# Finer accumulator hand-over between VectorE and TensorE, and a new placement of the top-k mask steps and the down-projection split in the MLP phase

A Trainium2 kernel in raw Bass, reviewed for correctness before it was run.

## The reference

~~~python
import numpy as np
import jax
import jax.numpy as jnp
def _softmax(x, axis=-1):
    return jax.nn.softmax(x, axis=axis)
def _gelu(x):
    return jax.nn.gelu(x, approximate=True)
def _silu(x):
    return jax.nn.silu(x)
def _sigmoid(x):
    return jax.nn.sigmoid(x)
def _layernorm(x, axis=-1, eps=1e-05):
    m = jnp.mean(x, axis=axis, keepdims=True)
    v = jnp.var(x, axis=axis, keepdims=True)
    return (x - m) / jnp.sqrt(v + eps)
def _scatter_add(tgt, idx, src, axis=0):
    return tgt.at[idx].add(src)
def _segment_sum(src, seg, n):
    return jax.ops.segment_sum(src, seg, n)
kernel_name = 'mk_hybrid_d1_jaxref_r8_9882a5'
def setup_inputs(seed: int=0):
    np.random.seed(seed)
    _w = jnp.asarray
    def _L0_attn_a_setup():
        import jax, jax.numpy as jnp
        import numpy as np
        import math
        B, L, D, H = (32, 64, 512, 32)
        HD = D // H
        key = jax.random.key(seed)
        ks = jax.random.split(key, 9)
        s = 1.0 / math.sqrt(D)
        return {'x': jax.random.normal(ks[0], (B, L, D), jnp.float32), 'Wq': jax.random.normal(ks[1], (D, D), jnp.float32) * s, 'bq': jax.random.normal(ks[2], (D,), jnp.float32) * s, 'Wk': jax.random.normal(ks[3], (D, D), jnp.float32) * s, 'bk': jax.random.normal(ks[4], (D,), jnp.float32) * s, 'Wv': jax.random.normal(ks[5], (D, D), jnp.float32) * s, 'bv': jax.random.normal(ks[6], (D,), jnp.float32) * s, 'Wo': jax.random.normal(ks[7], (D, D), jnp.float32) * s, 'bo': jax.random.normal(ks[8], (D,), jnp.float32) * s}
    _L0_attn_a_in = _L0_attn_a_setup()
    def _L0_attn_b_setup():
        import jax, jax.numpy as jnp
        import numpy as np
        K_FACTOR = 0.5
        key = jax.random.key(seed)
        k1, k2, k3, k4 = jax.random.split(key, 4)
        B, S, H, I = (1, 256, 512, 1376)
        x = jax.random.normal(k1, (B, S, H), dtype=jnp.float32)
        w_gate = jax.random.normal(k2, (I, H), dtype=jnp.float32) * 0.02
        w_up = jax.random.normal(k3, (I, H), dtype=jnp.float32) * 0.02
        w_down = jax.random.normal(k4, (H, I), dtype=jnp.float32) * 0.02
        return {'x': x, 'w_gate': w_gate, 'w_up': w_up, 'w_down': w_down}
    _L0_attn_b_in = _L0_attn_b_setup()
    def _L0_ffn_setup():
        import jax, jax.numpy as jnp
        import numpy as np
        GROUP_SIZE = 128
        def dequantize(imatrix, scales, zeros, group_size, out_dtype):
            rs = jnp.repeat(scales, group_size, axis=0)
            rz = jnp.repeat(zeros, group_size, axis=0)
            return ((imatrix.astype(rs.dtype) - rz.astype(rs.dtype)) * rs).astype(out_dtype)
        key = jax.random.key(seed)
        ks = jax.random.split(key, 10)
        H, I, G = (512, 1792, GROUP_SIZE)
        B, S = (4, 256)
        x = jax.random.normal(ks[0], (B, S, H), dtype=jnp.float32)
        gate_w = jax.random.randint(ks[1], (H, I), 0, 16, dtype=jnp.int32)
        gate_z = jax.random.randint(ks[2], (H // G, I), 0, 16, dtype=jnp.int32)
        gate_s = jax.random.uniform(ks[3], (H // G, I), dtype=jnp.float32) * 0.01
        up_w = jax.random.randint(ks[4], (H, I), 0, 16, dtype=jnp.int32)
        up_z = jax.random.randint(ks[5], (H // G, I), 0, 16, dtype=jnp.int32)
        up_s = jax.random.uniform(ks[6], (H // G, I), dtype=jnp.float32) * 0.01
        down_w = jax.random.randint(ks[7], (I, H), 0, 16, dtype=jnp.int32)
        down_z = jax.random.randint(ks[8], (I // G, H), 0, 16, dtype=jnp.int32)
        down_s = jax.random.uniform(ks[9], (I // G, H), dtype=jnp.float32) * 0.01
        return {'x': x, 'gate_w': gate_w, 'gate_z': gate_z, 'gate_s': gate_s, 'up_w': up_w, 'up_z': up_z, 'up_s': up_s, 'down_w': down_w, 'down_z': down_z, 'down_s': down_s}
    _L0_ffn_in = _L0_ffn_setup()
    _d = {'L0_attn_a_x': _L0_attn_a_in['x'], 'L0_attn_a_Wq': _L0_attn_a_in['Wq'], 'L0_attn_a_bq': _L0_attn_a_in['bq'], 'L0_attn_a_Wk': _L0_attn_a_in['Wk'], 'L0_attn_a_bk': _L0_attn_a_in['bk'], 'L0_attn_a_Wv': _L0_attn_a_in['Wv'], 'L0_attn_a_bv': _L0_attn_a_in['bv'], 'L0_attn_a_Wo': _L0_attn_a_in['Wo'], 'L0_attn_a_bo': _L0_attn_a_in['bo'], 'L0_attn_b_w_gate': _L0_attn_b_in['w_gate'], 'L0_attn_b_w_up': _L0_attn_b_in['w_up'], 'L0_attn_b_w_down': _L0_attn_b_in['w_down'], 'L0_ffn_gate_w': _L0_ffn_in['gate_w'], 'L0_ffn_gate_z': _L0_ffn_in['gate_z'], 'L0_ffn_gate_s': _L0_ffn_in['gate_s'], 'L0_ffn_up_w': _L0_ffn_in['up_w'], 'L0_ffn_up_z': _L0_ffn_in['up_z'], 'L0_ffn_up_s': _L0_ffn_in['up_s'], 'L0_ffn_down_w': _L0_ffn_in['down_w'], 'L0_ffn_down_z': _L0_ffn_in['down_z'], 'L0_ffn_down_s': _L0_ffn_in['down_s']}
    _x0 = _d['L0_attn_a_x']
    _d['L0_attn_a_x'] = jax.random.normal(jax.random.fold_in(jax.random.key(seed), 1), (2, 1024, 512), dtype=_x0.dtype)
    del _x0
    return _d
def reference(L0_attn_a_x, L0_attn_a_Wq, L0_attn_a_bq, L0_attn_a_Wk, L0_attn_a_bk, L0_attn_a_Wv, L0_attn_a_bv, L0_attn_a_Wo, L0_attn_a_bo, L0_attn_b_w_gate, L0_attn_b_w_up, L0_attn_b_w_down, L0_ffn_gate_w, L0_ffn_gate_z, L0_ffn_gate_s, L0_ffn_up_w, L0_ffn_up_z, L0_ffn_up_s, L0_ffn_down_w, L0_ffn_down_z, L0_ffn_down_s):
    def _L0_attn_a_ref(x, Wq, bq, Wk, bk, Wv, bv, Wo, bo):
        import jax, jax.numpy as jnp
        import numpy as np
        import math
        B, L, D, H = (32, 64, 512, 32)
        HD = D // H
        b, l, d = x.shape
        h, hd = (H, HD)
        q = (x @ Wq.T + bq).reshape(b, l, h, hd).transpose(0, 2, 1, 3)
        k = (x @ Wk.T + bk).reshape(b, l, h, hd).transpose(0, 2, 1, 3)
        v = (x @ Wv.T + bv).reshape(b, l, h, hd).transpose(0, 2, 1, 3)
        scores = jnp.einsum('bhqd,bhkd->bhqk', q, k) / math.sqrt(hd)
        causal = jnp.tril(jnp.ones((l, l), bool))
        scores = jnp.where(causal, scores, -jnp.inf)
        att = jax.nn.softmax(scores, axis=-1)
        out = jnp.einsum('bhqk,bhkd->bhqd', att, v)
        out = out.transpose(0, 2, 1, 3).reshape(b, l, d)
        return out @ Wo.T + bo
    def _L0_attn_b_ref(x, w_gate, w_up, w_down):
        import jax, jax.numpy as jnp
        import numpy as np
        K_FACTOR = 0.5
        s = jax.nn.silu(jnp.einsum('bsh,ih->bsi', x, w_gate))
        B, S, I = s.shape
        k = int(K_FACTOR * I)
        _, idx = jax.lax.top_k(-jnp.abs(s), k)
        flat = s.reshape(B * S, I)
        rows = jnp.arange(B * S)[:, None]
        flat = flat.at[rows, idx.reshape(B * S, k)].set(0.0)
        s = flat.reshape(B, S, I)
        s = s * jnp.einsum('bsh,ih->bsi', x, w_up)
        return jnp.einsum('bsi,hi->bsh', s, w_down)
    def _L0_ffn_ref(x, gate_w, gate_z, gate_s, up_w, up_z, up_s, down_w, down_z, down_s):
        import jax, jax.numpy as jnp
        import numpy as np
        GROUP_SIZE = 128
        def dequantize(imatrix, scales, zeros, group_size, out_dtype):
            rs = jnp.repeat(scales, group_size, axis=0)
            rz = jnp.repeat(zeros, group_size, axis=0)
            return ((imatrix.astype(rs.dtype) - rz.astype(rs.dtype)) * rs).astype(out_dtype)
        dt = x.dtype
        gate_proj = dequantize(gate_w, gate_s, gate_z, GROUP_SIZE, dt)
        up_proj = dequantize(up_w, up_s, up_z, GROUP_SIZE, dt)
        down_proj = dequantize(down_w, down_s, down_z, GROUP_SIZE, dt)
        gate = jax.nn.silu(jnp.dot(x, gate_proj))
        up = jnp.dot(x, up_proj)
        return jnp.dot(gate * up, down_proj)
    x = L0_attn_a_x
    x = x + _L0_attn_a_ref(_layernorm(x, axis=-1), L0_attn_a_Wq, L0_attn_a_bq, L0_attn_a_Wk, L0_attn_a_bk, L0_attn_a_Wv, L0_attn_a_bv, L0_attn_a_Wo, L0_attn_a_bo)
    x = x + _L0_ffn_ref(_layernorm(x, axis=-1), L0_ffn_gate_w, L0_ffn_gate_z, L0_ffn_gate_s, L0_ffn_up_w, L0_ffn_up_z, L0_ffn_up_s, L0_ffn_down_w, L0_ffn_down_z, L0_ffn_down_s)
    x = x + _L0_attn_b_ref(_layernorm(x, axis=-1), L0_attn_b_w_gate, L0_attn_b_w_up, L0_attn_b_w_down)
    x = x + _L0_ffn_ref(_layernorm(x, axis=-1), L0_ffn_gate_w, L0_ffn_gate_z, L0_ffn_gate_s, L0_ffn_up_w, L0_ffn_up_z, L0_ffn_up_s, L0_ffn_down_w, L0_ffn_down_z, L0_ffn_down_s)
    return x
_drawn_inputs = setup_inputs
def setup_inputs(seed=0):
    import zlib
    import numpy as np
    out = dict(_drawn_inputs(seed))
    spreads = {}
    factors = {'L0_attn_a_bq': 8.0, 'L0_attn_a_bk': 8.0}
    for name, (base, spread) in spreads.items():
        noise = np.random.default_rng([zlib.crc32(name.encode()), seed]).standard_normal(out[name].shape)
        drawn = base * np.exp(spread * noise) if base else spread * noise
        out[name] = jnp.asarray(drawn.astype(out[name].dtype))
    for name, factor in factors.items():
        out[name] = (out[name] * factor).astype(out[name].dtype)
    return out
~~~

## The kernel before

This version passed the check below.

Parts that the change does not touch are left out, as marked.

~~~python
import concourse.bass as bass
from concourse import mybir
from contextlib import ExitStack
F32 = mybir.dt.float32
F16 = mybir.dt.float16
BF16 = mybir.dt.bfloat16
I32 = mybir.dt.int32
ALU = mybir.AluOpType
ACT = mybir.ActivationFunctionType
AX = mybir.AxisListType
P = 128
B, L, D = 2, 1024, 512
NTOK = B * L
H, HD = 32, 16
KB = D // P
I_FFN = 1792
JB = I_FFN // P
I_TK = 1376
TKC = 4
TKW = I_TK // TKC
TKB = -(-I_TK // P)
KZERO = int(0.5 * I_TK)
EPS = 1e-5
XS = 2.0 ** 11
WS = 2.0 ** 10
QS = 4.0
OS = 2.0 ** 6
HS = 2.0 ** 4
ONES = QS * QS
MASKED = -1.0e30
SCALE = 0.25 / (QS * QS)
# ... lines 32 to 47 left out
def first_then_loop(eng, n, peeled=1):
    for i in range(min(peeled, n)):
        yield i
    if n > peeled:
# ... lines 52 to 55 left out
def build(nc, x, WqT, bq, WkT, bk, WvT, bv, WoT, bo, wgT, wuT, wdT,
          gate_w, gate_z, gate_s, up_w, up_z, up_s, down_w, down_z, down_s, out):
    dram = lambda name, shape, dt: nc.dram_tensor(name, shape, dt, kind="Internal").ap()
# ... lines 59 to 64 left out
    with ExitStack() as keep:
        sbk = lambda n, s, d: keep.enter_context(nc.sbuf_tensor(n, s, d))
# ... lines 67 to 73 left out
        X = sbk("X", [P, NTOK // P, D], F32)
        phase_output(nc, x, WoT, bo, ident, o_scr, X)
        phase_mlp(nc, ident, w_gate, w_up, w_down, wgu_scr, wd_scr, X, out)
def phase_project(nc, x, WqT, bq, WkT, bk, WvT, bv,
                  gate_w, gate_z, gate_s, up_w, up_z, up_s, ident, w_gate, w_up, q_scr, k_scr, v_scr):
    NCH, TPC = 4, 4
    CW = NTOK // NCH
    SPC = 2 * KB + TPC
    QK_SLOTS = 2 * KB
    with ExitStack() as ctx:
        sb = lambda n, s, d: ctx.enter_context(nc.sbuf_tensor(n, s, d))
        pb = lambda n, s, d: ctx.enter_context(nc.psum_tensor(n, s, d))
        sem = lambda n: ctx.enter_context(nc.semaphore(n))
# ... lines 87 to 101 left out
        PW = I_FFN // 2
# ... lines 103 to 144 left out
        NPIECE = len(pieces)
        SLOTS = NCH * SPC
# ... lines 147 to 149 left out
        RSTD_AT, XN_AT = 2, 4
# ... lines 151 to 369 left out
def phase_attend(nc, ident, q_scr, k_scr, v_scr, o_scr, down_w, down_z, down_s, w_down, wgT, wuT, wdT, wgu_scr, wd_scr):
    QH = 4
    NQ = B * H // QH
    GPB = H // QH
    QR = QH * HD
    NB = L // P
    KR = 4 * HD
    BANK = 512
    units1 = []
    for qb in range(NB):
        for k0 in range(0, (qb + 1) * P, BANK):
            w = min(BANK, (qb + 1) * P - k0)
            n = 1 << (min(BANK // w, QH).bit_length() - 1)
            units1 += [(j, j + n, qb, k0, w) for j in range(0, QH, n)]
    N1 = len(units1)
# ... lines 385 to 391 left out
    HALF = NB // 2
    assert N1 % 2 == 0 and N2 % 2 == 0
    with ExitStack() as ctx:
        sb = lambda n, s, d: ctx.enter_context(nc.sbuf_tensor(n, s, d))
        pb = lambda n, s, d: ctx.enter_context(nc.psum_tensor(n, s, d))
        sem = lambda n: ctx.enter_context(nc.semaphore(n))
        Q = [sb(f"Q{i}", [KR + 1, QH, L], F16) for i in range(2)]
        K = [sb(f"K{i}", [KR + 1, QH, L], F16) for i in range(2)]
        V = [sb(f"V{i}", [P, NB, QR], F32) for i in range(2)]
# ... lines 401 to 418 left out
        JH, DW = JB // 2, D // 4
# ... lines 420 to 456 left out
        for j in range(TKB):
            rows = min(P, I_TK - j * P)
            tk_pieces.append((rows, D, wdT[j * P:j * P + rows, :],
                              [(wd_scr[j, 0:rows, p, :], lambda t, p=p, rows=rows: t[0:rows, p, 0:D]) for p in range(2)]))
        NTK = len(tk_pieces)
        block = ctx.enter_context(nc.Block())
        QK_DMAS = 16 * 7
# ... lines 464 to 597 left out
        def _(pe):
            pe.wait_ge(cst, 4)
            pe.wait_ge(one_in[0], 32)
            def maxima_unit(n, h, i, u):
# ... lines 602 to 608 left out
                for j in range(j0, j1):
                    o = s1[u % 2][:, (j - j0) * w:(j - j0 + 1) * w]
                    mm = nc.tensor.matmul(o, Q[i][:, j, qb * P:(qb + 1) * P], K[i][:, j, k0:k0 + w],
                                          start=True, stop=not diag)
                    if diag:
                        mm = nc.tensor.matmul(o[:, w - P:w], identb[:, :], mask_q[:, :], start=False, stop=True)
# ... lines 615 to 619 left out
            def shifted_unit(n, h, i, u):
# ... lines 621 to 625 left out
                for j in range(j0, j1):
                    o0 = (j - j0) * L // (j1 - j0)
                    for c in range(0, L - q0, BANK):
                        w = min(BANK, L - q0 - c)
                        mm = nc.tensor.matmul(s2[u % 2][:, o0 + c:o0 + c + w], K[i][:, j, q0:q0 + P],
                                              Q[i][:, j, q0 + c:q0 + c + w], start=True, stop=c > 0)
# ... lines 632 to 653 left out
            def slot(n, h, i, first=False, last=False):
                hn = h + 1 if i else h
                for kind, a, b in order:
                    if kind == "shifted":
                        shifted_unit(n, h, i, a)
                    elif kind == "products":
                        products(n, i, a, b)
                    elif kind == "products before" and not first:
                        products(n - 1, 1 - i, a, b)
                    elif kind == "output before" and not first:
                        output_transpose(n - 1)
                    elif kind == "maxima" and not last:
                        maxima_unit(n + 1, hn, 1 - i, a)
                    elif kind == "maxima end" and not last:
                        maxima_transpose(n + 1)
            for u in range(N1):
# ... lines 670 to 680 left out
        def _(act):
# ... lines 682 to 694 left out
            def slot(n, first=False):
                for kind, a, b in order:
                    if kind == "shifted":
                        exp(n, a)
                    elif kind == "products before" and not first:
                        copy_out(n - 1)
            slot(0, first=True)
# ... lines 702 to 705 left out
        def _(dve):
# ... lines 707 to 732 left out
            def slot(n, h, i, first=False):
                hn = h + 1 if i else h
                for kind, a, b in order:
                    if kind == "maxima":
                        maxima(n + 1, hn, 1 - i, a)
                    elif kind == "output before" and not first:
                        divide(n - 1, h if i else h - 1, 1 - i)
                    elif kind == "maxima end":
# ... lines 741 to 747 left out
def attend_order(units1, units2, NB, QH, BANK):
    HOP = 80
    LEAD = 300
    NS = 3
    L = NB * P
# ... lines 753 to 755 left out
    for _slot in range(NS):
# ... lines 757 to 764 left out
        while rest or shifted or maxima:
# ... lines 766 to 769 left out
            if shifted:
                kb = units2[shifted[0][1]][2]
                if (kb < 2 or kb - 2 in multiplied) and (kb == 0 or not rest or rest[0][0] == "products"):
                    t = max(bank2[n2 % 2], row_in if shifted[0][1] == 0 else 0)
                    able.append((max(pe, t), 1 if act < pe + LEAD else 4, shifted))
            if rest:
# ... lines 776 to 780 left out
                elif kb in exps:
                    able.append((max(pe, exps[kb], divided), 2, rest))
            start, _rank, queue = min(able, key=lambda c: (c[0], c[1]))
            kind, a, b = item = queue.pop(0)
            order.append(item)
# ... lines 786 to 821 left out
def phase_output(nc, x, WoT, bo, ident, o_scr, X):
    NT = NTOK // P
    with ExitStack() as ctx:
        sb = lambda n, s, d: ctx.enter_context(nc.sbuf_tensor(n, s, d))
        pb = lambda n, s, d: ctx.enter_context(nc.psum_tensor(n, s, d))
        sem = lambda n: ctx.enter_context(nc.semaphore(n))
# ... lines 828 to 911 left out
        def _(dve):
# ... lines 913 to 920 left out
            def add(t, i):
                wait(dve, mm_ok, t + 1)
                wait(dve, xb_ok, t + 1)
                xt = X[:, bass.ds(t, 1), :] if not isinstance(t, int) else X[:, t:t + 1, :]
                xt = xt.rearrange("p o d -> p (o d)")
                nc.vector.scalar_tensor_tensor(out=xt, in0=pmm[i][:, :], scalar=1.0 / (OS * WS), in1=xt,
# ... lines 927 to 936 left out
def phase_mlp(nc, ident, w_gate, w_up, w_down, wgu_scr, wd_scr, X, out):
    TPC = 2
    NC = NTOK // P // TPC
    CW = TPC * P
    NBITS = 31
    UNSCALE = 1.0 / (XS * WS)
    GU = TKC * TPC
    DB = 3
    DG = -(-TKB // DB)
    DU = TPC * DG
    RING = 4
    assert 2 * KZERO == I_TK
    ROWS_LAST = I_TK - (TKB - 1) * P
    JJ = JB // 2
    JJ2 = len(F2_BITS)
    with ExitStack() as ctx:
        sb = lambda n, s, d: ctx.enter_context(nc.sbuf_tensor(n, s, d))
        pb = lambda n, s, d: ctx.enter_context(nc.psum_tensor(n, s, d))
        sem = lambda n: ctx.enter_context(nc.semaphore(n))
# ... lines 956 to 969 left out
        T = sb("T", [P, TPC], I32)
        TF = T[:, :].bitcast(F32)
# ... lines 972 to 1048 left out
        dn_ok = sem("dn_ok")
        xa_ok = sem("xa_ok")
        ring_in = [sem(f"ring_in{i}") for i in range(RING)]
        gm_ok = sem("gm_ok")
# ... lines 1053 to 1071 left out
        def _(sp):
# ... lines 1073 to 1075 left out
            def load_g(k):
                for f in range(2 * TKC):
                    c, m, s = f // 2, f % 2, f % RING
                    if f < RING:
                        wait_held(sp, regs, (dm_ok, DU * (k - 1) + DG + f + 1))
                    else:
                        wait_held(sp, regs, (gm_ok, GU * k + TPC * (c - 1)))
                    sp.dma_start(ring[:, s, 0:2 * KB * TKW], wgu_scr[m, c].rearrange("p a k w -> p (a k w)")
                                 ).then_inc(ring_in[s], 16)
            def load_d(k):
                for d in range(DG):
                    wait_held(sp, regs, (gm_ok, GU * k + TPC * (3 + d // 2)))
                    full = min(DB, TKB - 1 - DB * d)
                    sp.dma_start(ring[:, d, 0:full * 2 * D].rearrange("p (j w) -> p j w", j=full),
                                 wd_scr[DB * d:DB * d + full].rearrange("j p a d -> p j (a d)")).then_inc(ring_in[d], 16)
# ... lines 1091 to 1093 left out
            def store(k, users):
                wait_held(sp, regs, (xa_ok, TPC * users))
                sp.dma_start(out[bass.ds(k * CW, CW), :].rearrange("(t p) d -> p t d", p=P),
                             X[:, bass.ds(k * TPC, TPC), :]).then_inc(o_st, 16)
# ... lines 1098 to 1100 left out
            with sp.Fori(1, NC - 1) as k:
                load_d(k)
                store(k - 1, 3 * k + 2)
                load_g(k + 1)
            load_d(NC - 1)
            store(NC - 2, 3 * (NC - 1) + 1)
            store(NC - 1, 3 * NC)
            sp.wait_ge(o_st, 16 * NC)
        @block.gpsimd
        def _(pool):
            nc.gpsimd.memset(neghalf[:, :], -0.5).then_inc(half_ok, 1)
            pool.wait_ge(half_ok, 1)
            def mask(k, t):
                wait(pool, f_ok, FIN * k + FIN_KEPT[t])
                nc.gpsimd.tensor_tensor(pp[:, t, :], pp[:, t, :], kept[:, :], ALU.mult).then_inc(hm_ok, 1)
            def ffn(f, k=None, plan=(), fin=(), norm_of=None):
                for jj, _bits in ffn_pairs(pool, plan):
                    for i in range(2):
                        wait(pool, hh_ok, JB * f + 2 * jj + i + 1)
                        nc.gpsimd.tensor_tensor(hT[i][:, 1, :], h[i][:, :], hT[i][:, 0, :], ALU.subtract
                                                ).then_inc(hl_ok, 1)
                    if norm_of and is_first(jj):
                        norm_of[0].on_pool(pool, norm_of[1])
                    for t in range(TPC):
                        if fin and isinstance(jj, int) and jj == JJ - 3 + 2 * t:
                            mask(k, t)
            n1.on_pool(pool, 0)
            for b in range(NBITS):
                i = NBITS - 1 - b
                nc.gpsimd.memset(pow2[:, i:i + 1], float(2 ** b)).then_inc(cst, 1)
                nc.gpsimd.memset(nextb[:, i:i + 1], 2 ** (b - 1) if b else 0).then_inc(cst, 1)
            ffn(0)
            n1.on_pool(pool, 1)
            ng.on_pool(pool, 0)
            for k in steps(pool):
                _before, plan1, plan2, _between, fin = search_plan(k)
                if not is_last(k):
                    ffn(f1_at(k)[0], k, plan1)
                if is_first(k):
                    ng.on_pool(pool, k + 1)
                else:
                    ffn(f2_at(k)[0], k, plan2, fin, norm_of=None if is_last(k) else (ng, k + 1))
                if not fin:
                    for t in range(TPC):
                        mask(k, t)
                n2.on_pool(pool, k)
                if not is_late(k):
                    n1.on_pool(pool, k + 2)
            ffn(2 * NC - 1)
        @block.tensor
        def _(pe):
            def ffn(norm, c, f, u, g_done, norm_of=None, tail=None):
                wait(pe, norm.lo_ok, TPC * (c + 1))
                def block_of(j, i):
                    wait(pe, h_ok, JB * f + j - 1)
                    if is_first(j - i):
                        wait(pe, gp_ok, GU * g_done - 1 + i)
                    for w, bank in ((w_gate, ga[i]), (w_up, ub[i])):
                        ops = [(a, k, b) for k in range(KB) for a, b in ((0, 0), (0, 1), (1, 0))]
                        for n, (a, k, b) in enumerate(ops):
                            m = nc.tensor.matmul(bank[:, 0:CW], w[:, a, k, bass.ds(j * P, P)], norm.xT[:, b, k, :],
                                                 start=(n == 0), stop=(n == len(ops) - 1))
                    m.then_inc(gu_ok, 1)
                def down(j, i, start=False, stop=False):
                    pe.wait_ge(hl_ok, JB * f + j + 1)
                    if start:
                        wait(pe, xa_ok, TPC * u)
                    for t in range(TPC):
                        for a, b in ((0, 0), (0, 1), (1, 0)):
                            m = nc.tensor.matmul(acc[t][:, :], hT[i][:, a, t * P:(t + 1) * P],
                                                 w_down[:, b, bass.ds(j, 1), :].rearrange("p o d -> p (o d)"),
                                                 start=(start and a == 0 and b == 0), stop=(stop and a == 1))
                    m.then_inc(dn_ok, 1)
                for jj in first_then_loop(pe, JJ, 3 if norm_of else 2):
                    for i in range(2):
                        block_of(2 * jj + i, i)
                        if not is_first(jj):
                            down(2 * jj + i - 2, i, start=(isinstance(jj, int) and jj == 1 and i == 0))
                        elif tail:
                            tail(i)
                    if norm_of and isinstance(jj, int) and jj == 2:
                        norm_of[0].on_tensor(pe, norm_of[1])
                return lambda i: down(JB - 2 + i, i, stop=(i == 1))
            def gates(k, f_done, norms=()):
                wait(pe, ng.lo_ok, TPC * (k + 1))
                wait(pe, h_ok, JB * f_done)
                for c in range(TKC):
                    for t in range(TPC):
                        v = TPC * c + t
                        part, which, nchunk = norm_part(norms, v)
                        if part == 2:
                            which.on_tensor(pe, nchunk)
                        wait(pe, gp_ok, GU * k + v - 1)
                        for m in range(2):
                            s = (2 * c + m) % RING
                            if t == 0:
                                wait(pe, ring_in[s], (64 if s == RING - 1 else 48) * k + 16 * (c // 2 + 1))
                            wr = ring[:, s, 0:2 * KB * TKW].rearrange("p (a k w) -> p a k w", a=2, k=KB)
                            ops = [(a, kb, b) for kb in range(KB) for a, b in ((0, 0), (0, 1), (1, 0))]
                            for n, (a, kb, b) in enumerate(ops):
                                mm = nc.tensor.matmul((ga, ub)[m][v % 2][:, 0:TKW], ng.xT[:, a, kb, t * P:(t + 1) * P],
                                                      wr[:, b, kb, :], start=(n == 0), stop=(n == len(ops) - 1))
                        mm.then_inc(gm_ok, 1)
            def down_tk(k, tail=None):
                def turn(v):
                    t, d = v // DG, v % DG
                    if d == 0:
                        wait(pe, hm_ok, TPC * k + t + 1)
                    wait(pe, dl_ok, DU * k + v - 1)
                    for n, j in enumerate(range(DB * d, min(DB * (d + 1), TKB))):
                        w = min(P, I_TK - j * P)
                        m = nc.tensor.transpose(tr[v % 2][0:w, n, :], pp[:, t, j * P:j * P + w], ident[:, :])
                    m.then_inc(dt_ok, 1)
                def product(v):
                    t, d = v // DG, v % DG
                    if v == 0:
                        wait(pe, xa_ok, TPC * d_at(k))
                    if t == 0:
                        s = d
                        wait(pe, ring_in[s], (64 if s == RING - 1 else 48) * k + 32 + (32 if s == RING - 1 else 16))
                    wait(pe, dl_ok, DU * k + v + 1)
                    for n, j in enumerate(range(DB * d, min(DB * (d + 1), TKB))):
                        w = min(P, I_TK - j * P)
                        wr = ring[0:w, d, n * 2 * D:(n + 1) * 2 * D].rearrange("p (a d) -> p a d", a=2)
                        for a, b in ((0, 0), (0, 1), (1, 0)):
                            m = nc.tensor.matmul(acc[t][:, :], dT[v % 2][0:w, a, n, :], wr[:, b, :],
                                                 start=(j == 0 and a == 0 and b == 0), stop=(j == TKB - 1 and a == 1))
                    m.then_inc(dm_ok, 1)
                turn(0)
                if tail:
                    tail(0)
                    tail(1)
                for v in range(DU):
                    if v + 1 < DU:
                        turn(v + 1)
                    product(v)
            n1.on_tensor(pe, 0)
            tail = ffn(n1, 0, 0, 0, 0)
            tail(0)
            tail(1)
            n1.on_tensor(pe, 1)
            ng.on_tensor(pe, 0)
            gates(0, 1)
            for k in steps(pe):
                tail = None
                if not is_last(k):
                    tail = ffn(n1, k + 1, *f1_at(k), k + 1)
                if is_first(k):
                    tail(0)
                    tail(1)
                    tail = None
                    ng.on_tensor(pe, k + 1)
                else:
                    tail = ffn(n2, k - 1, *f2_at(k), k + 1, norm_of=None if is_last(k) else (ng, k + 1), tail=tail)
                down_tk(k, tail)
                if not is_last(k):
                    gates(k + 1, 2 * k + 2, gates_norms(k, n1, n2))
                else:
                    n2.on_tensor(pe, k)
            tail = ffn(n2, NC - 1, 2 * NC - 1, 3 * NC - 1, NC)
            tail(0)
            tail(1)
        @block.scalar
        def _(act):
            nc.scalar.preload_act_table(ACT.Silu)
            def signs(k, i):
                wait(act, u_ok, NBITS * k + i) if not isinstance(i, int) or i else wait(act, t0_ok, k + 1)
                wait(act, p_ok, NBITS * k + i)
                nc.scalar.activation(junk_a[:, :], ax[:, 1, :], ACT.Sign, scale=-1.0, bias=TF[:, 1:2],
                                     accum_out=cnt[:, 1:2]).then_inc(c1_ok, 1)
            def ffn(f, k=None, plan=(), norm_of=None):
                for jj, bits in ffn_pairs(act, plan):
                    for i in range(2):
                        j = 2 * jj + i
                        act.wait_ge(gu_ok, JB * f + j + 1)
                        wait(act, h_ok, JB * f + j - 1)
                        nc.scalar.activation(g[i][:, :], ga[i][:, 0:CW], ACT.Silu, scale=UNSCALE).then_inc(si_ok, 1)
                        for b in bits[i][:1]:
                            signs(k, b)
                        act.wait_ge(h_ok, JB * f + j + 1)
                        wait(act, dn_ok, JB * f + j - 1)
                        nc.scalar.activation(hT[i][:, 0, :], h[i][:, :], ACT.Copy).then_inc(hh_ok, 1)
# ... lines 1283 to 1286 left out
            def gates(k, norms=()):
# ... lines 1288 to 1302 left out
                wait(act, ab_ok, GU * (k + 1))
            def down_tk(k):
                for v in range(DU):
                    wait(act, dt_ok, DU * k + v + 1)
                    wait(act, dm_ok, DU * k + v - 1)
                    for rows, n0, n1_ in split_rows(v % DG):
                        m = nc.scalar.activation(dT[v % 2][0:rows, 0, n0:n1_, :], tr[v % 2][0:rows, n0:n1_, :], ACT.Copy)
                        m.then_inc(dh_ok, 1)
# ... lines 1311 to 1315 left out
            for k in steps(act):
                before, plan1, plan2, between, _fin = search_plan(k)
                for i in before:
                    signs(k, i)
                if not is_last(k):
                    ffn(f1_at(k)[0], k, plan1)
                if is_first(k):
                    ng.on_scalar(act, k + 1)
                for i in between:
                    signs(k, i)
                if not is_first(k):
                    ffn(f2_at(k)[0], k, plan2, norm_of=None if is_last(k) else (ng, k + 1))
                down_tk(k)
                if not is_last(k):
                    gates(k + 1, gates_norms(k, n1, n2))
                else:
# ... lines 1332 to 1334 left out
        def _(dve):
            def first_trials(k):
                wait(dve, ab_ok, GU * (k + 1))
                wait(dve, f_ok, FIN * k)
                nc.vector.memset(TF[:, :], 2.0).then_inc(t0_ok, 1)
            def count(k, i):
# ... lines 1341 to 1351 left out
                wait(dve, p_ok, n + 1)
                nc.vector.scalar_tensor_tensor(out=T[:, :], in0=pat[:, :], scalar=col(nextb), in1=T[:, :],
                                               op0=ALU.bitwise_xor, op1=ALU.bitwise_xor).then_inc(u_ok, 1)
            def search(k, i):
                count(k, i)
                flip(k, i)
            def masks(k):
                t1 = TF[:, 1:2]
                S = []
                for t in range(TPC):
                    if t == 0:
                        S.append(lambda: nc.vector.tensor_copy(thr[:, 0:1], TF[:, 0:1]))
                    else:
                        S.append(lambda: nc.vector.scalar_tensor_tensor(
                            out=succ[:, :], in0=t1, scalar=2.0 ** -24 * (1 + 2.0 ** -10), in1=t1, op0=ALU.mult, op1=ALU.add))
                        S.append(lambda: nc.vector.tensor_tensor(step[:, :], succ[:, :], t1, ALU.subtract))
                        S.append(lambda: nc.vector.tensor_scalar(junk[:, :], ax[:, 1, :], succ[:, :], 0.0, ALU.is_lt, ALU.add,
                                                                 accum_out=below[:, :]))
                        S.append(lambda: nc.vector.tensor_scalar(below[:, :], below[:, :], float(KZERO), None, ALU.is_lt))
                        S.append(lambda: nc.vector.scalar_tensor_tensor(
                            out=thr[:, 1:2], in0=step[:, :], scalar=below[:, :], in1=t1, op0=ALU.mult, op1=ALU.add))
                    th = thr[:, t:t + 1]
                    S.append(lambda t=t, th=th: nc.vector.tensor_scalar(
                        junk[:, :], ax[:, t, :], th, 0.0, ALU.is_lt, ALU.add, accum_out=nlow[:, t:t + 1]))
                    S.append(lambda t=t: nc.vector.tensor_scalar(
                        nties[:, t:t + 1], nlow[:, t:t + 1], -1.0, float(KZERO), ALU.mult, ALU.add))
                    S.append(lambda t=t, th=th: nc.vector.tensor_scalar(eq[:, :], ax[:, t, :], th, None, ALU.is_equal))
                    S.append(lambda: nc.vector.tensor_tensor_scan(eqn[:, :], eq[:, :], eq[:, :], 0.0, ALU.add, ALU.max))
                    S.append(lambda t=t: nc.vector.scalar_tensor_tensor(
                        out=eqn[:, :], in0=eqn[:, :], scalar=nties[:, t:t + 1], in1=eq[:, :], op0=ALU.is_le, op1=ALU.mult))
                    S.append(lambda t=t, th=th: nc.vector.scalar_tensor_tensor(
                        out=kept[:, :], in0=ax[:, t, :], scalar=th, in1=eqn[:, :], op0=ALU.is_ge, op1=ALU.subtract))
                assert len(S) == FIN
                def run(n):
                    wait(dve, f_ok, FIN * k + n)
                    if n == 0:
                        wait(dve, u_ok, NBITS * (k + 1))
                    if n == FIN - 1:
                        wait(dve, hm_ok, TPC * k + 1)
                    S[n]().then_inc(f_ok, 1)
                return run
            def ffn(f, k=None, plan=(), fin=(), seam=None):
                run = masks(k) if fin else None
                for jj, bits in ffn_pairs(dve, plan):
                    for i in range(2):
                        j = 2 * jj + i
                        wait(dve, si_ok, JB * f + j + 1)
                        wait(dve, hl_ok, JB * f + j - 1)
                        nc.vector.scalar_tensor_tensor(out=h[i][:, :], in0=ub[i][:, 0:CW], scalar=HS * UNSCALE,
                                                       in1=g[i][:, :], op0=ALU.mult, op1=ALU.mult).then_inc(h_ok, 1)
                        if seam and is_first(jj) and i == 1:
                            take_in(seam[0], f=seam[1])
                        for b in bits[i]:
                            search(k, b)
                        if seam and isinstance(jj, int) and jj < 3:
                            c, _f_before, u_before = seam
                            if (jj, i) == (0, 1):
                                dve.wait_ge(xa_ok, TPC * (u_before + 1))
                                ng.statistics(dve, c)
                            elif (jj, i) == (1, 0):
                                ng.normalise(dve, c)
                            elif (jj, i) == (2, 1):
                                ng.low_parts(dve, c)
                        if fin and isinstance(jj, int) and jj >= JJ2:
                            m = 2 * (jj - JJ2) + i
                            M = 2 * (JJ - JJ2) - 1
                            for n in range(FIN * m // M, min(FIN, FIN * (m + 1) // M)):
                                run(n)
            def take_in(c, f=None, dm=None):
                for t in range(TPC):
                    if f is not None:
                        wait(dve, dn_ok, JB * (f + 1))
                    else:
                        wait(dve, dm_ok, DU * dm + DG * (t + 1))
                    nc.vector.scalar_tensor_tensor(out=tile_of(c, t), in0=acc[t][:, :], scalar=1.0 / (HS * WS),
                                                   in1=tile_of(c, t), op0=ALU.mult, op1=ALU.add).then_inc(xa_ok, 1)
            def gates(k, norms=()):
                wait(dve, dt_ok, DU * k)
                for c in range(TKC):
                    for t in range(TPC):
                        v = TPC * c + t
                        part, which, nchunk = norm_part(norms, v)
                        if part == 0:
                            which.statistics(dve, nchunk)
                        elif part == 1:
                            which.normalise(dve, nchunk)
                        elif part == 2:
                            which.low_parts(dve, nchunk)
                        wait(dve, gs_ok, GU * k + v + 1)
                        nc.vector.scalar_tensor_tensor(out=pp[:, t, c * TKW:(c + 1) * TKW], in0=ub[v % 2][:, 0:TKW],
                                                       scalar=HS * UNSCALE, in1=sg[v % 2][:, :], op0=ALU.mult,
                                                       op1=ALU.mult).then_inc(gp_ok, 1)
            def down_tk(k):
                for v in range(DU):
                    wait(dve, dh_ok, (DU + 2) * k + v + 1 + (v // DG) + (v % DG == DG - 1))
                    parts = split_rows(v % DG)
                    for n, (rows, n0, n1_) in enumerate(parts):
                        m = nc.vector.tensor_tensor(dT[v % 2][0:rows, 1, n0:n1_, :], tr[v % 2][0:rows, n0:n1_, :],
                                                    dT[v % 2][0:rows, 0, n0:n1_, :], ALU.subtract)
                    m.then_inc(dl_ok, 1)
            def norm(which, c, users):
                wait(dve, xa_ok, TPC * users)
                which.statistics(dve, c)
                which.normalise(dve, c)
                which.low_parts(dve, c)
            n1.statistics(dve, 0)
            n1.normalise(dve, 0)
            n1.low_parts(dve, 0)
            ffn(0)
            norm(n1, 1, 0)
            take_in(0, f=0)
            norm(ng, 0, 1)
            dve.wait_ge(cst, 2 * NBITS)
            gates(0)
            for k in steps(dve):
                before, plan1, plan2, between, fin = search_plan(k)
                first_trials(k)
                for i in before:
                    search(k, i)
                if not is_last(k):
                    f, u = f1_at(k)
                    ffn(f, k, plan1)
                    seam = (k + 1, f, u)
                    if is_first(k):
                        take_in(k + 1, f=f)
                        norm(ng, k + 1, u + 1)
                for i in between:
                    search(k, i)
                if not is_first(k):
                    f, u = f2_at(k)
                    ffn(f, k, plan2, fin=fin, seam=None if is_last(k) else seam)
                    take_in(k - 1, f=f)
                if not fin:
                    run = masks(k)
                    for n in range(FIN):
                        run(n)
                down_tk(k)
                take_in(k, dm=k)
                wait(dve, xa_ok, TPC * (d_at(k) + 1))
                if not is_last(k):
                    gates(k + 1, gates_norms(k, n1, n2))
                else:
                    norm(n2, k, d_at(k) + 1)
            ffn(2 * NC - 1)
            take_in(NC - 1, f=2 * NC - 1)
N_CHUNKS = NTOK // P // 2
FIN = 18
FIN_KEPT = (7, 18)
N_BITS = 31
PAIRS = I_FFN // P // 2
F2_BITS = ((1, 0), (2, 1), (2, 1), (1, 1))
N_BITS2 = sum(map(sum, F2_BITS))
def is_late(k):
    return isinstance(k, int) and k >= N_CHUNKS - 2
def is_last(k):
    return isinstance(k, int) and k == N_CHUNKS - 1
def steps(eng):
    yield 0
    with eng.Fori(1, N_CHUNKS - 2) as k:
        yield k
    yield N_CHUNKS - 2
    yield N_CHUNKS - 1
def f2_at(k):
    return (2 * k, 3 * k) if is_last(k) else (2 * k + 1, 3 * k + 1)
def d_at(k):
    return 3 * k + 1 if is_last(k) else 3 * k + 2
def bits_of(jj, base):
    return (base + 3 * jj, base + 3 * jj + 1), (base + 3 * jj + 2,)
def search_plan(k):
    if is_first(k):
        return (0,), (1, PAIRS), None, range(1 + 3 * PAIRS, N_BITS), ()
    if is_last(k):
        n = N_BITS - N_BITS2
        return range(0, n), None, (n, F2_BITS), (), (True,)
    return (0,), (1, PAIRS), (1 + 3 * PAIRS, F2_BITS), (), (True,)
def ffn_pairs(eng, plan):
    none = ((), ())
    if not plan:
        for jj in first_then_loop(eng, PAIRS, 2):
            yield jj, none
        return
    base, n = plan
    if n == PAIRS:
        for jj in first_then_loop(eng, n, 2):
            yield jj, bits_of(jj, base)
        return
    for jj in range(PAIRS):
        bits = []
        for count in F2_BITS[jj] if jj < len(F2_BITS) else (0, 0):
            bits.append(tuple(range(base, base + count)))
            base += count
        yield jj, bits
def split_rows(d):
    blocks = min(3, TKB - 3 * d)
    if 3 * d + blocks == TKB:
        return [(P, 0, blocks - 1), (I_TK - (TKB - 1) * P, blocks - 1, blocks)]
    return [(P, 0, blocks)]
def gates_norms(k, n1, n2):
    return ((n2, k),) if is_late(k) else ((n2, k), (n1, k + 2))
def norm_part(norms, v):
    if v // 4 < len(norms):
        return (v % 4,) + norms[v // 4]
    return 3, None, None
def kernel(**inputs):
    import numpy as np
    import concourse.bacc as bacc
    from concourse.bass_utils import run_bass_kernel_spmd
    nc = bacc.Bacc("TRN2", target_bir_lowering=False, num_devices=1)
    a = {k.replace("L0_", ""): np.asarray(v) for k, v in inputs.items()}
    arrays = {"x": a["attn_a_x"].reshape(NTOK, D)}
    for n in "qkvo":
        arrays[f"W{n}T"] = a[f"attn_a_W{n}"].T
        arrays[f"b{n}"] = a[f"attn_a_b{n}"]
    for n in "qk":
        arrays[f"b{n}"] = arrays[f"b{n}"].reshape(KB, P).T
    arrays["wgT"] = a["attn_b_w_gate"].T
# ... lines 1568 to 1573 left out
    aps = {k: nc.dram_tensor(f"in_{k}", v.shape, mybir.dt.from_np(v.dtype), kind="ExternalInput").ap()
           for k, v in arrays.items()}
    out = nc.dram_tensor("out", (NTOK, D), F32, kind="ExternalOutput").ap()
# ... lines 1577 to 1580 left out
~~~

## The change

The change shortens the seams around the down projections in `phase_mlp`. TensorE now waits for each accumulator bank separately, so it can start tile 0 while VectorE still drains tile 1. VectorE does the first low-part split before it takes in the previous FFN result, and in the first chunk it interleaves the splits with the mask steps. A table, `MASKS_AT`, replaces the even division of the 18 mask steps over the last FFN blocks.

~~~diff
--- before.py
+++ after.py
@@ -1162,11 +1162,11 @@
                                                  start=(n == 0), stop=(n == len(ops) - 1))
                     m.then_inc(gu_ok, 1)
                 def down(j, i, start=False, stop=False):
                     pe.wait_ge(hl_ok, JB * f + j + 1)
-                    if start:
-                        wait(pe, xa_ok, TPC * u)
                     for t in range(TPC):
+                        if start:
+                            wait(pe, xa_ok, TPC * (u - 1) + t + 1)
                         for a, b in ((0, 0), (0, 1), (1, 0)):
                             m = nc.tensor.matmul(acc[t][:, :], hT[i][:, a, t * P:(t + 1) * P],
                                                  w_down[:, b, bass.ds(j, 1), :].rearrange("p o d -> p (o d)"),
                                                  start=(start and a == 0 and b == 0), stop=(stop and a == 1))
@@ -1212,10 +1212,10 @@
                         m = nc.tensor.transpose(tr[v % 2][0:w, n, :], pp[:, t, j * P:j * P + w], ident[:, :])
                     m.then_inc(dt_ok, 1)
                 def product(v):
                     t, d = v // DG, v % DG
-                    if v == 0:
-                        wait(pe, xa_ok, TPC * d_at(k))
+                    if d == 0:
+                        pe.wait_ge(xa_ok, TPC * (d_at(k) - 1) + t + 1)
                     if t == 0:
                         s = d
                         wait(pe, ring_in[s], (64 if s == RING - 1 else 48) * k + 32 + (32 if s == RING - 1 else 16))
                     wait(pe, dl_ok, DU * k + v + 1)
@@ -1413,10 +1413,9 @@
                             elif (jj, i) == (2, 1):
                                 ng.low_parts(dve, c)
                         if fin and isinstance(jj, int) and jj >= JJ2:
                             m = 2 * (jj - JJ2) + i
-                            M = 2 * (JJ - JJ2) - 1
-                            for n in range(FIN * m // M, min(FIN, FIN * (m + 1) // M)):
+                            for n in range(*MASKS_AT[m:m + 2]):
                                 run(n)
             def take_in(c, f=None, dm=None):
                 for t in range(TPC):
                     if f is not None:
@@ -1440,10 +1439,10 @@
                         wait(dve, gs_ok, GU * k + v + 1)
                         nc.vector.scalar_tensor_tensor(out=pp[:, t, c * TKW:(c + 1) * TKW], in0=ub[v % 2][:, 0:TKW],
                                                        scalar=HS * UNSCALE, in1=sg[v % 2][:, :], op0=ALU.mult,
                                                        op1=ALU.mult).then_inc(gp_ok, 1)
-            def down_tk(k):
-                for v in range(DU):
+            def down_tk(k, units):
+                for v in units:
                     wait(dve, dh_ok, (DU + 2) * k + v + 1 + (v // DG) + (v % DG == DG - 1))
                     parts = split_rows(v % DG)
                     for n, (rows, n0, n1_) in enumerate(parts):
                         m = nc.vector.tensor_tensor(dT[v % 2][0:rows, 1, n0:n1_, :], tr[v % 2][0:rows, n0:n1_, :],
@@ -1479,14 +1478,17 @@
                     search(k, i)
                 if not is_first(k):
                     f, u = f2_at(k)
                     ffn(f, k, plan2, fin=fin, seam=None if is_last(k) else seam)
+                    down_tk(k, range(1))
                     take_in(k - 1, f=f)
-                if not fin:
+                    down_tk(k, range(1, DU))
+                else:
                     run = masks(k)
                     for n in range(FIN):
                         run(n)
-                down_tk(k)
+                        down_tk(k, MASKS_DOWN.get(n, ()))
+                    down_tk(k, range(DG, DU))
                 take_in(k, dm=k)
                 wait(dve, xa_ok, TPC * (d_at(k) + 1))
                 if not is_last(k):
                     gates(k + 1, gates_norms(k, n1, n2))
@@ -1498,8 +1500,10 @@
 FIN = 18
 FIN_KEPT = (7, 18)
 N_BITS = 31
 PAIRS = I_FFN // P // 2
+MASKS_DOWN = {12: (0,), 13: (1,), 15: (2,), 16: (3,)}
+MASKS_AT = (0, 5, 7, 13, 16, FIN)
 F2_BITS = ((1, 0), (2, 1), (2, 1), (1, 1))
 N_BITS2 = sum(map(sum, F2_BITS))
 def is_late(k):
     return isinstance(k, int) and k >= N_CHUNKS - 2
~~~

## The check

The check is the build for the chip, then a run in the instruction-level simulator with its race detector on. The run must end, and the outputs must be finite and agree with the reference within bounds. The ways it can end:

A. it passes
B. a data race: two accesses to the same memory (SBUF, PSUM or DRAM) that nothing orders, a PSUM bank conflict among them
C. a semaphore race: a wait that different increments can meet, or an increment or clear that is not ordered with a wait and can change what the wait sees
D. deadlock or hang: instructions wait on each other for ever, whether the build finds the cycle, the simulator stops, or the run times out
E. NaN or inf turns up in an output or on the way
F. wrong values: finite, but they differ from the reference by more than the check allows
G. a read of memory that was never written or still holds another tile's data, or an access out of bounds
H. the build refuses the kernel: no space, an operand or instruction that the hardware rules do not allow, or a check of the builder such as low-precision accumulation
I. the chip stops the program with an error

## The review, before the run

**Per-tile waits on `xa_ok` (safe).** Only `take_in` on VectorE increments `xa_ok`, once per tile in order. `down` now waits for `TPC * (u - 1) + t + 1`, which is 2u-1 for tile 0 and 2u for tile 1. With u = 0 the values are -1 and 0. The helper `wait` already receives such values, as in `JB * f + j - 1`.

In `product`, `d == 0` occurs at v = 0 and v = 4 (`DG` = 4, `DU` = 8), with waits 2·d_at-1 and 2·d_at. At k = 0 these are 3 and 4, and both take-ins are issued earlier. `acc[0]` and `acc[1]` are [128, 512] fp32, one bank each, so writing one while the other drains does not collide.

**`down_tk(k, range(1))` before `take_in` (no cycle).** TensorE issues `turn(0)` before both `tail` calls. ScalarE's copy needs only `dt_ok` and the previous chunk's `dm_ok`. VectorE can therefore finish unit 0 without the take-in. The take-in then needs `dn_ok` from the tails, which do not need `dl_ok`.

**`MASKS_DOWN` at k = 0 (safe).** Units 0 to 3 follow steps 12, 13, 15 and 16. Unit 3 needs `turn(3)` and `product(1)`, and TensorE issues both before `turn(4)`, which needs step 17. `range(DG, DU)` covers units 4 to 7, so all eight run once.

**`MASKS_AT` (fault).** `JB` = 14, `JJ` = `PAIRS` = 7 and `JJ2` = 4. For `plan2`, `ffn_pairs` yields jj = 0..6, so `m = 2 * (jj - JJ2) + i` takes six values, 0 to 5. Six intervals need seven boundaries, and `(0, 5, 7, 13, 16, FIN)` has six.

For m = 0..4 the slices give steps 0-4, 5-6, 7-12, 13-15 and 16-17, which is all 18. For m = 5, `MASKS_AT[5:7]` is `(18,)`, and `range(*(18,))` is `range(0, 18)`. All 18 steps run again. The old formula gave `range(18, 18)` there, which was empty.

**What the second pass does at k = 1.** Chunk 0 leaves `f_ok` at 18 and the first pass raises it to 36. In the second pass `wait(dve, f_ok, FIN * k + n)` asks for 18 to 35, already met, so no step waits for its predecessor.

Step 1 reads `thr[:, 0:1]`, which step 0 has just written, with no effective wait. The Trainium skill, "VectorE: DVE Perf Modes", says that consecutive VectorE instructions with such a dependence need a semaphore and can otherwise read stale data.

Across engines, step 6 rewrites `kept` with tile 0's mask. GpSimd's `mask(k, 1)` reads `kept` after `f_ok >= 36` and after its subtract for block 13. That block's `h` is issued just before the second pass. Nothing makes VectorE wait for that read: `hm_ok >= TPC * k + 1` guards only step 17 and is already met by `mask(k, 0)`.

**Later trips.** `f_ok` ends chunk 1 at 54 instead of 36. At k = 2, `mask(2, 0)` asks for 43 and passes before any mask of that chunk exists. Every first-pass step wait is also met in advance. Wrong values would follow, but the unordered accesses come first.

**Other outcomes.** Too many increments only loosen waits, so no hang follows. Only VectorE increments `f_ok`, and the earlier passing kernel already relies on in-order increments from one engine (`h_ok`), so a semaphore race is less likely than a data race. Operands, shapes and dtypes are unchanged, so the build should accept it. All buffers have been written before the repeated steps.

Least trust: `range(*MASKS_AT[m:m + 2])` at m = 5.

A 3%, B 84%, C 4%, D 1%, E 1%, F 5%, G 1%, H 1%, I 0%.

Forecast: B.

## The result

The version failed with a data race.

~~~text
RaceCondition: Single-core race (core 0)
READ(thr) without proper synchronization with prior op WRITE(thr) which is DVE instruction #1280, but this READ is only synchronized with DVE instructions through #1277.
Prior Instruction I-12247 : DVE TensorCopy wait:S[u_ok]>=R[DVE_tmp_12147] out=[dt.float32@thr_set:[[2, 128], [1, 1]]] in=[dt.float32@T_set:[[2, 128], [1, 1]]]  update:S[f_ok]++1
Current Instruction I-12249 : DVE TensorScalarPtr wait:S[f_ok]>=R[DVE_tmp_12151] out=[dt.float16@junk_set:[[1376, 128], [1, 1376]], dt.float32@nlow_set:[[2, 128], [1, 1]]] in=[dt.float32@ax_set:[[2752, 128], [1, 1376]], dt.float32@thr_set:[[2, 128], [1, 1]], 0] op0=AluOpType.is_lt reverse0=False op1=AluOpType.add reverse1=False apply_transpose=False is_tensor_scalar_addr=False is_scalar_tensor_tensor=False is_tensor_tensor_scan=False negate_second_output=False  update:S[f_ok]++1
~~~

## The repair

A later version passed the same check. Against the failing version:

~~~diff
--- before.py
+++ after.py
@@ -1496,19 +1496,19 @@
                     norm(n2, k, d_at(k) + 1)
             ffn(2 * NC - 1)
             take_in(NC - 1, f=2 * NC - 1)
 N_CHUNKS = NTOK // P // 2
 FIN = 18
 FIN_KEPT = (7, 18)
 N_BITS = 31
 PAIRS = I_FFN // P // 2
 MASKS_DOWN = {12: (0,), 13: (1,), 15: (2,), 16: (3,)}
-MASKS_AT = (0, 5, 7, 13, 16, FIN)
+MASKS_AT = (0, 5, 7, 13, 16, FIN, FIN)
 F2_BITS = ((1, 0), (2, 1), (2, 1), (1, 1))
 N_BITS2 = sum(map(sum, F2_BITS))
 def is_late(k):
     return isinstance(k, int) and k >= N_CHUNKS - 2
 def is_last(k):
     return isinstance(k, int) and k == N_CHUNKS - 1
 def steps(eng):
     yield 0
     with eng.Fori(1, N_CHUNKS - 2) as k:
~~~

## Why

**The lines.** In `ffn`, mask steps are placed by `for n in range(*MASKS_AT[m:m + 2]):` with `m = 2 * (jj - JJ2) + i`. `PAIRS` is 1792 // 128 // 2 = 7 and `JJ2` is `len(F2_BITS)` = 4. The plan with masks yields jj = 0 to 6, so m runs from 0 to 5.

Six intervals need seven boundaries. `MASKS_AT = (0, 5, 7, 13, 16, FIN)` has six. For m = 5 the slice holds one element, `(18,)`. Python reads `range(18)` as 0 to 17, so all 18 steps are issued a second time. The old code gave `range(18, 18)` there, which is empty.

**How the race arises.** Each step waits for `FIN * k + n` on `f_ok` and adds one. Chunk 0 uses the `else` branch and leaves `f_ok` at 18. In the first pass of chunk 1, step 1 waits for 19, and only step 0 of that pass can supply it. That pass is ordered.

After the first pass `f_ok` is 36. In the second pass step 0 again copies into `thr[:, 0:1]`. Step 1 reads that column and waits for 19, a value met long before. Nothing then orders the read after the new write.

**The tool message fits.** The prior instruction is a TensorCopy that writes `thr` and waits on `u_ok`. Only step 0 has that form. The current one reads `ax` and `thr`, writes `junk` and `nlow`, and waits on `f_ok`, which is step 1; step 12 has the same form but reads `thr[:, 1:2]`, which step 0 does not write. The register operands in the waits fit the `Fori` body, where k is not a constant.

The numbers fit too, if only compute instructions are counted. The order is step 16, step 17, the `h` product of block 13, then the second step 0. With that step 0 at #1280, step 16 is #1277. Step 17 of chunk 1 waits for 18 + 17 = 35, which covers the increments up to step 16. That is the reported limit, "only synchronized with DVE instructions through #1277".

**The repair.** The only changed line is `MASKS_AT = (0, 5, 7, 13, 16, FIN, FIN)`. The slice for m = 5 becomes `(18, 18)`, an empty range. Each step is then issued once per chunk, and `f_ok` rises by 18 per chunk, as the waits of VectorE and GpSimd assume. This removes the cause; no wait was added to quiet the detector.

**What has nothing to do with it.** The per-tile `xa_ok` waits in `down` and `product`, the `units` argument of `down_tk`, the split before `take_in` and `MASKS_DOWN` are unchanged in the version that passed.

**Not settled.** The message names no trip. Chunk 1 follows from the count, as the first place where a step's wait is met in advance. What would have failed after this point was not run.

## On a chip

Probably yes, though not run: by the code, `f_ok` would stand at 54 after chunk 1, so `mask(2, 0)` could pass its wait for 43 and multiply by an old `kept`. The reported read itself is of the kind that the Trainium skill, "VectorE: DVE Perf Modes", measured as stale on trn2 (there a [P,1] statistic from `tensor_reduce`, used as the next instruction's scalar operand with no semaphore between; here the writer is a copy and the wait is already met). In chunk 1 a stale `thr[:, 0:1]` would hold the same threshold, because the second pass copies the same `TF[:, 0:1]`, so wrong numbers would more likely come from `kept` and from later chunks.

## The review in hindsight

The review was right in letter and cause. The deciding step was to count both sides of the table: "Six intervals need seven boundaries, and `(0, 5, 7, 13, 16, FIN)` has six." It then evaluated the short slice as Python does, giving `range(0, 18)` and not an error or an empty range.

It carried the extra pass into the semaphore: with `f_ok` at 36, waits for 18 to 35 are already met. The first consequence it named, step 1 reading `thr[:, 0:1]` just after step 0 wrote it, is the pair in the tool message. It also argued that unordered accesses would come before the wrong values of later chunks, which settled B over F. The parts it marked safe were all kept in the version that passed. No real flaw is visible in it.

## What to carry to other kernels

When a formula for splitting work is replaced by a table of boundaries, count the intervals that the loop visits and check that the table has one more entry than that. Evaluate the last slice by hand: in Python `range(*t[m:m + 2])` with one element left runs from 0 up to that element, so work already issued is issued again. When an instruction can be issued more often than its semaphore arithmetic assumes, recompute the waits: where a wait asks for at least a value, increments in excess let later waits pass too early.
